# A change to a kernel

A Trainium2 kernel in raw Bass. Each change is traced through the code before it is run; then its result is given, and at the end why.

## The inputs

From the reference program:

~~~python
kernel_name = 'mk_prb_d1_jaxref_r8_2a11e2'
_drawn_inputs = setup_inputs
def setup_inputs(seed: int=0):
    np.random.seed(seed)
    _w = jnp.asarray
    def _L0_attn_setup():
        import jax, jax.numpy as jnp
        import numpy as np
        NUM_HEADS = 16
        def _rope_tables(seq_len, head_dim, dtype):
            pos = jnp.arange(seq_len, dtype=jnp.float32)
            inv = jnp.power(10000.0, -2.0 * jnp.arange(head_dim // 2, dtype=jnp.float32) / head_dim)
            ang = pos[:, None] * inv[None, :]
            cos = jnp.repeat(jnp.cos(ang), 2, axis=-1).astype(dtype)
            sin = jnp.repeat(jnp.sin(ang), 2, axis=-1).astype(dtype)
            return (cos[None, None], sin[None, None])
        def _rotate_half_interleaved(x):
            x2 = jnp.stack([-x[..., 1::2], x[..., ::2]], axis=-1)
            return x2.reshape(x.shape)
        key = jax.random.key(seed)
        k0, k1, k2, k3 = jax.random.split(key, 4)
        B, N, C = (2, 256, 128)
        s = 1.0 / np.sqrt(C)
        return {'x': jax.random.normal(k0, (B, N, C), dtype=jnp.float32), 'Wq': jax.random.normal(k1, (C, C), dtype=jnp.float32) * s, 'Wk': jax.random.normal(k2, (C, C), dtype=jnp.float32) * s, 'Wv': jax.random.normal(k3, (C, C), dtype=jnp.float32) * s}
    _L0_attn_in = _L0_attn_setup()
    def _L0_ffn_setup():
        import jax, jax.numpy as jnp
        import numpy as np
        B, S, E, H, NE, TOP_K = (4, 256, 128, 256, 8, 2)
        key = jax.random.key(seed)
        ks = jax.random.split(key, 5)
        s = 0.02
        return {'x': jax.random.normal(ks[0], (B, S, E), jnp.float32), 'w1': jax.random.normal(ks[1], (NE, E, H), jnp.float32) * s, 'b1': jnp.zeros((NE, H), jnp.float32), 'w2': jax.random.normal(ks[2], (NE, H, H), jnp.float32) * s, 'b2': jnp.zeros((NE, H), jnp.float32), 'w3': jax.random.normal(ks[3], (NE, H, E), jnp.float32) * s, 'b3': jnp.zeros((NE, E), jnp.float32), 'gate_w': jax.random.normal(ks[4], (E, NE), jnp.float32) * s, 'gate_b': jnp.zeros((NE,), jnp.float32)}
    _L0_ffn_in = _L0_ffn_setup()
    _d = {'L0_attn_x': _L0_attn_in['x'], 'L0_attn_Wq': _L0_attn_in['Wq'], 'L0_attn_Wk': _L0_attn_in['Wk'], 'L0_attn_Wv': _L0_attn_in['Wv'], 'L0_ffn_w1': _L0_ffn_in['w1'], 'L0_ffn_b1': _L0_ffn_in['b1'], 'L0_ffn_w2': _L0_ffn_in['w2'], 'L0_ffn_b2': _L0_ffn_in['b2'], 'L0_ffn_w3': _L0_ffn_in['w3'], 'L0_ffn_b3': _L0_ffn_in['b3'], 'L0_ffn_gate_w': _L0_ffn_in['gate_w'], 'L0_ffn_gate_b': _L0_ffn_in['gate_b']}
    _x0 = _d['L0_attn_x']
    _d['L0_attn_x'] = jax.random.normal(jax.random.fold_in(jax.random.key(seed), 1), (4, 1024, 128), dtype=_x0.dtype)
    del _x0
    return _d
def setup_inputs(seed=0):
    import zlib
    import numpy as np
    out = dict(_drawn_inputs(seed))
    spreads = {'L0_ffn_b1': (0.0, 0.8),
     'L0_ffn_b2': (0.0, 0.8),
     'L0_ffn_b3': (0.0, 0.333),
     'L0_ffn_gate_b': (0.0, 0.47)}
    factors = {'L0_ffn_w1': 8.0, 'L0_ffn_w2': 8.0, 'L0_ffn_w3': 8.0, 'L0_ffn_gate_w': 2.893}
    for name, (base, spread) in spreads.items():
        noise = np.random.default_rng([zlib.crc32(name.encode()), seed]).standard_normal(out[name].shape)
        drawn = base * np.exp(spread * noise) if base else spread * noise
        out[name] = jnp.asarray(drawn.astype(out[name].dtype))
    for name, factor in factors.items():
        out[name] = (out[name] * factor).astype(out[name].dtype)
    return out
~~~

## The kernel

This version passes the check below. Parts that the changes do not touch are left out, as marked.

~~~python
# ... lines 1 to 3 stand in the diff
F32 = mybir.dt.float32
F32R = mybir.dt.float32r
I32 = mybir.dt.int32
U32 = mybir.dt.uint32
ACT = mybir.ActivationFunctionType
ALU = mybir.AluOpType
AX = mybir.AxisListType
P = 128
B, N, C = 4, 1024, 128
H, D = 16, 8
HG = 4
G = H // HG
STEPS = B * G
TILES = B * N // P
BT = N // P
HALF = N // 2
MT = N // P
SCALE = float(D) ** -0.5
EPS = 1e-5
E_, HID = 8, 256
ST = 128
UNIT_ROOM = (2 * B * N + E_ * (ST - 1)) // ST
PAIRS = B * N // ST
SINGLES = UNIT_ROOM - 2 * PAIRS
SLOT_TILES = PAIRS + SINGLES
# ... lines 29 to 31 left out
UNITS = 2 * MT * 2
BLOCKS = 2 * MT
HALF_GROUPS = -(-MT * HG // 3)
GROUPS = 2 * HALF_GROUPS
KEYS_READ = HALF_GROUPS + (MT * HG // 2 - 1) // 3 + 1
GROUP_RING = 4
SCORE_RING = 3
PROB_RING = 4
SPLIT = 9
GROUPED = 2
GATHER = 5
SAFE_SCORE = 60.0
ROWS = 4 * D
# ... lines 45 to 57 left out
def heads_of(g):
    r = g % HALF_GROUPS
    return [divmod(n, HG) for n in range(3 * r, min(3 * r + 3, MT * HG))]
def block_ending_in(g):
    for mt, h in heads_of(g):
        if h == HG - 1:
            return g // HALF_GROUPS * MT + mt
# ... lines 65 to 71 stand in the diff
TURN_PLACES = (1, MT // 2)
WIN = 16
JOB_PLACE = {1: 0, 3: 2, 5: 4, 7: 5, 9: 6, 12: 8, 14: 10, 16: 12, 18: 13, 20: 14}
def value_tiles(b, n):
    return range(3 * n, min(3 * n + 3, BT)) if b == 0 else range(2 * n, 2 * n + 2)
def plan_jobs():
    turns = {BLOCKS * t + TURN_PLACES[t >= GROUPED]: ("turn", t - 1) for t in range(1, SPLIT)}
# ... lines 79 to 87 left out
        for half in range(2):
# ... lines 89 to 94 left out
        for part in range(2):
# ... lines 96 to 98 left out
    jobs.update((divmod(n, BLOCKS), job) for n, job in turns.items())
# ... lines 100 to 108 left out
def aux_of_turn(t, half=0):
    if isinstance(t, int) and t < SPLIT:
        return AUX[("turn", t)]
    return t + (len(AUX) - SPLIT + half)
def build(nc, x, Wq, Wk, Wv, w1, b1, w2, b2, w3, b3, gw, gb, rope_cos, rope_sin, consts, out):
    ctx = ExitStack()
    with ctx:
        def sb(name, shape, dt=F32):
            return ctx.enter_context(nc.sbuf_tensor(name, shape, dt))
# ... lines 118 to 129 left out
        ident, before, ones = cst[:, 0:P], cst[:, P:2 * P], cst[:, 2 * P:3 * P]
# ... lines 131 to 134 left out
        k_st = sb("k_st", [P, N], F32R)
        q_st = sb("q_st", [P, N], F32R)
        v_rows = sb("v_st", [P, MT * HG * 32 + WIN])
        v_st = v_rows[:, 0:MT * HG * 32].rearrange("p (m h w) -> p m h w", m=MT, h=HG)
        probs = sb("probs", [P, PROB_RING, HG, HALF])
# ... lines 140 to 156 left out
        bound_row = sb("bound_row", [1, 2])
        flag_i = sb("flag_i", [1, 1], I32)
        stats = sb("stats", [P, TILES, 6])
        mean = sb("mean", [P, TILES])
        std = sb("std", [P, 4, TILES])
        rt = sb("rt", [P, 12, TILES, E_])
        rs = sb("rs", [P, 8, TILES])
# ... lines 164 to 169 stand in the diff
            if g % 4 < 2:
                return squares[:, g % 4, :]
            return attn_all[:, STEPS - 8 + 2 * (g % 4):STEPS - 6 + 2 * (g % 4)].rearrange("p t k c -> p (t k c)")
        def low(g):
            return parts[:, g % 4, (2, 1)[g % 2], :]
        work = sb("work", [P, 9 * 1024])
        def part(lo, size):
            return work[:, lo:lo + size]
# ... lines 178 to 185 left out
        xs_sb = part(2048, 1024).rearrange("p (q n) -> p q n", q=4)
        xsT = part(3072, 512).rearrange("p (a n) -> p a n", a=2)
        h1, h2 = (part(lo, 1024).rearrange("p (a k n) -> p a k n", a=2, k=2) for lo in (3584, 4608))
        y_sb = part(5632, 512).rearrange("p (a k c) -> p a k c", a=2, k=2)
        b3_sb = part(6144, E_ * C).rearrange("p (e c) -> p e c", e=E_)
# ... lines 191 to 196 stand in the diff
        score_ps = [bank(2 * k, 2) for k in range(SCORE_RING)]
        o_ps, aux_ps = bank(6), bank(7)
        proj_ps = [bank(2, 2), bank(4, 2)]
        v0_ps = [bank(6), bank(7)]
        def score_slot(j, pair):
# ... lines 202 to 207 stand in the diff
        h1_ps, h2_ps = [bank(2), bank(5)], [bank(3), bank(4)]
        names = """x_loaded0 x_loaded0b x_loaded1 x_loaded2 x_loaded3 small_loaded gate_loaded rope_loaded0 rope_loaded1 bias_loaded
            wT_made wT_copied stats_made std_made rows_made batch_rows_made trans_done xnT0_made proj_done proj_read
            rot_made0 rot_made1 hi_made0 hi_made1 again_made0 again_made1 lo_made0 lo_made1 sq_made0 sq_made1 parts_stored0 parts_stored1 parts_stored2 parts_stored3
# ... lines 212 to 218 stand in the diff
            fb_loaded fb_v_loaded fb_scores fb_max fb_shift fb_exp fb_turned fb_copied fb_pv fb_chain fb_normed fb_ready fb_stored""".split()
        S = {n: sem(n) for n in names}
        parts_stored, rot_made, hi_made, again_made, lo_made, sq_made, y_stored, xs_in, rope_loaded, exchanged = (
            [S[f"{n}{k}"] for k in range(4 if n in ("parts_stored", "xs_in") else 2)] for n in ("parts_stored", "rot_made", "hi_made", "again_made", "lo_made", "sq_made", "y_stored",
# ... lines 223 to 225 left out
        def _(sp):
# ... lines 227 to 229 left out
            for m in range(2):
# ... lines 231 to 233 left out
                if m == 0:
# ... lines 235 to 237 left out
                    sp.dma_start(wvg[:, C:VG], gw).then_inc(S["gate_loaded"], 16)
                    sp.dma_start(gbias[:], gb.rearrange("(a e) -> a e", a=1).partition_broadcast(P)).then_inc(S["gate_loaded"], 16)
                    sp.dma_start(x_all[:, BT:2 * BT, :], xv[:, 1]).then_inc(S["x_loaded1"], 16)
            for b in range(2, B):
                sp.dma_start(x_all[:, b * BT:(b + 1) * BT, :], xv[:, b]).then_inc(S[f"x_loaded{b}"], 16)
# ... lines 243 to 295 left out
            for t in range(SPLIT):
                for j in range(BLOCKS):
# ... lines 298 to 310 left out
                    if t == 1 and 2 <= j < 2 + ZERO_PIECES:
                        r = j - 2
                        sp.wait_ge(S["scores_done"], t * UNITS + 2 * j)
# ... lines 314 to 321 left out
                    if t * BLOCKS + j == EXPERT_LOADS[0]:
                        for u in range(2):
                            sp.wait_ge(hi_made[u], 2 * B)
                            sp.wait_ge(sq_made[u], 2 * B)
                        sp.dma_start(b3_sb.rearrange("p e c -> p (e c)"),
                                     b3.rearrange("(a e) c -> a (e c)", a=1).partition_broadcast(P)).then_inc(S["bias_loaded"], 16)
                        for k in range(4):
                            sp.wait_ge(parts_stored[k], 16 * B)
                    if t * BLOCKS + j in EXPERT_LOADS:
                        sp.wait_ge(S["scores_done"], group_units(t) + j * GROUPS // BLOCKS)
                        load_expert(EXPERT_LOADS.index(t * BLOCKS + j))
                    if (t, j) == (SPLIT - 1, MT + 2):
                        sp.wait_ge(S["aux_read"], AUX[("bound",)] + 1)
                        sp.wait_ge(S["x_scattered"], 16 * 2 * TILES)
                        for n in range(-2, 2):
                            load_rows(0, n, True)
            sp.wait_ge(S["scores_done"], group_units(SPLIT))
            load_half(k_st, k_d, SPLIT, 1, S["kb_loaded"])
            load_half(q_st, q_d, SPLIT, 1, S["q1_loaded"])
            for n in range(2, CYCLE):
                load_rows(0, n)
            with sp.Fori(1, CYCLES) as i:
                for n in range(CYCLE):
# ... lines 345 to 355 stand in the diff
            for n, (tile, tiles) in enumerate([(b * BT, BT) for b in range(B - 1)] + [((B - 1) * BT, BT // 2), (TILES - BT // 2, BT // 2)]):
                sp.wait_ge(S["out_ready"], n + 1)
                sp.dma_start(ov[:, tile // BT, tile % BT:tile % BT + tiles, :], xn_all[:, tile:tile + tiles, :]).then_inc(S["out_stored"], 16)
            with sp.If(sp.value_load(flag_i[0:1, 0:1], min_val=0, max_val=1)):
                for t in range(STEPS):
                    sp.wait_ge(S["fb_normed"], t * (HG * MT) + 1)
# ... lines 362 to 364 left out
                sp.wait_ge(S["out_stored"], 16 * (B + 1))
                for b in range(B):
                    sp.wait_ge(S["fb_ready"], b + 1)
                    sp.dma_start(ov[:, b], xn_all[:, b * BT:(b + 1) * BT, :]).then_inc(S["fb_stored"], 16)
                sp.wait_ge(S["fb_stored"], 16 * B)
            sp.wait_ge(S["out_stored"], 16 * (B + 1))
        @block.gpsimd
        def _(pool):
# ... lines 373 to 378 stand in the diff
                u = g % 2
                if g >= 2:
                    pool.wait_ge(lo_made[u], g // 2)
                    pool.wait_ge(again_made[u], g // 2)
                    pool.wait_ge(sq_made[u], g // 2)
                nc.gpsimd.tensor_tensor(rot[:, u, :], t_cos[:, u, :], t_sin[:, u, :], ALU.add).then_inc(rot_made[u], 1)
                pool.wait_ge(rot_made[u], g // 2 + 1)
            def low_part(g):
                u = g % 2
                pool.wait_ge(hi_made[u], g // 2 + 1)
                nc.gpsimd.tensor_tensor(low(g), rot[:, u, :], high(g).bitcast(F32), ALU.subtract).then_inc(lo_made[u], 1)
# ... lines 390 to 409 left out
            def block_done(n):
                pool.wait_ge(S["pv_done"], BLOCKS + n)
# ... lines 412 to 451 left out
        def _(act):
# ... lines 453 to 502 left out
            def group_exps(t, phase, first=False):
                for g in range(GROUPS):
                    if isinstance(t, int) and (t, g) == ROUTE_EXP:
                        act.wait_ge(S["max_made"], 1)
                        nc.scalar.activation(rt[:, 1], rt[:, 0], ACT.Exp).then_inc(S["exp_made"], 1)
                    act.wait_ge(S["scores_done"], group_units(t) + (g + 1))
                    if g >= GROUP_RING:
                        act.wait_ge(S["pv_done"], t * BLOCKS + (BLOCKS + blocks_full(g - GROUP_RING)))
                    elif first:
                        act.wait_ge(S["pv_done"], t * BLOCKS + BLOCKS)
                    elif isinstance(t, int) and t == GROUPED:
                        act.wait_ge(S["pv_done"], t * BLOCKS + (BLOCKS - PROB_RING + (3 * g + 2) // HG + 1))
                    else:
                        act.wait_ge(S["pv_done"], t * BLOCKS + blocks_full(g - GROUP_RING + GROUPS))
                    size = len(heads_of(g))
                    nc.scalar.activation(group_probs(phase, g)[:, 0:size, :],
                                         group_slot(g)[:, 0:size * HALF].rearrange("p (h n) -> p h n", n=HALF),
                                         ACT.Exp, scale=SCALE).then_inc(S["exp_done"], 1)
# ... lines 521 to 523 left out
            def gelus(i, tile):
                j, units = slot_tile(i, tile)[0:2]
                rows, par = slice(0, units * ST), tile % 2
                for n, (ready, signal, src, dst) in enumerate((("l1_done", "g1_done", h1_ps, h1), ("l2_done", "g2_done", h2_ps, h2))):
                    for k in range(2):
                        act.wait_ge(S[ready], j * 2 + (k + 1))
                        nc.scalar.activation(dst[:, par, k, rows], src[k][:, rows], ACT.Gelu, bias=b12_st[:, par, n, k:k + 1])\
                            .then_inc(S[signal], 1)
            gelus(0, -2)
            gelus(0, -1)
            with act.Fori(0, CYCLES) as i:
                for n in range(CYCLE):
# ... lines 536 to 545 stand in the diff
                    for n in range(HG * MT):
                        act.wait_ge(S["fb_shift"], t * (HG * MT) + (n + 1))
                        nc.scalar.activation(probs[:, 0, 0:2, :].rearrange("p h n -> p (h n)"), score_ps[0], ACT.Exp,
                                             scale=SCALE, bias=fb[:, 1:2]).then_inc(S["fb_exp"], 1)
        @block.vector
        def _(dve):
# ... lines 552 to 557 left out
            def statistics(lo, hi):
                for k in range(lo, hi):
                    if k == BT // 2:
                        dve.wait_ge(S["x_loaded0b"], 16)
                    if k % BT == 0:
                        dve.wait_ge(S[f"x_loaded{k // BT}"], 16)
                    nc.vector.bn_stats(stats[:, k, :], x_all[:, k, :]).then_inc(S["dve_pro_chain"], 1)
                dve.wait_ge(S["dve_pro_chain"], hi)
# ... lines 566 to 572 left out
                nc.vector.tensor_scalar(std[:, 1, t], std[:, 0, t], EPS, None, ALU.add).then_inc(S["stats_made"], 1)
# ... lines 574 to 599 left out
            def turn_parts(g):
# ... lines 601 to 609 left out
                nc.vector.tensor_tensor(t_sin[:, u, :], proj_ps[u][:, HALF:N], sin_sb[:, cols], ALU.mult).then_inc(S["proj_read"], 1)
            def rotate_first_queries():
                dve.wait_ge(S["proj_read"], 2)
                nc.vector.tensor_tensor(rot[:, 1, :], t_cos[:, 1, :], t_sin[:, 1, :], ALU.add).then_inc(rot_made[1], 1)
                dve.wait_ge(hi_made[1], 1)
# ... lines 615 to 621 stand in the diff
            def gate_logits(b, n, src):
                lo, tiles = value_tiles(b, n)[0], len(value_tiles(b, n))
                return nc.vector.tensor_tensor(logits[:, b * BT + lo:b * BT + lo + tiles, :],
                                               src[:, 0:tiles * VG].rearrange("p (m w) -> p m w", w=VG)[:, :, C:VG],
                                               gbias[:].rearrange("p (a e) -> p a e", a=1).to_broadcast([P, tiles, E_]), ALU.add)
# ... lines 627 to 637 left out
            def peak(b):
                dve.wait_ge(S["aux_done"], AUX[("norm", b)] + 1)
                nc.vector.tensor_reduce(peaks[:, b:b + 1], aux_ps, AX.X, ALU.max).then_inc(S["aux_read"], 1)
# ... lines 641 to 647 left out
            def copy_rows(b, half):
                dve.wait_ge(S["aux_done"], AUX[("rows", b, half)] + 1)
                nc.vector.tensor_copy(xnT[:, b, half * HALF:(half + 1) * HALF], aux_ps).then_inc(S["aux_read"], 1)
            def copy_values(b, n):
                lo, tiles = value_tiles(b, n)[0], len(value_tiles(b, n))
# ... lines 653 to 656 left out
                gate_logits(b, n, aux_ps).then_inc(S["aux_read"], 1)
            def plain_part(g, part):
                u, m = g % 2, g // 2 % 2
                lo = part * (HALF // 2)
                cols = slice(m * HALF + lo, m * HALF + lo + HALF // 2)
                dve.wait_ge(S["aux_done"], AUX[("plain", g, part)] + 1)
# ... lines 663 to 670 left out
            def join_parts(g, stage):
                u = g % 2
                if stage == 0:
                    dve.wait_ge(exchanged[u], 32 * (g // 2 - 1))
                    nc.vector.tensor_tensor(rot[:, u, :], t_cos[:, u, :], t_sin[:, u, :], ALU.add).then_inc(rot_made[u], 1)
# ... lines 676 to 678 left out
                elif stage == 1:
                    dve.wait_ge(hi_made[u], g // 2 + 1)
                    nc.vector.tensor_tensor(low(g), rot[:, u, :], high(g).bitcast(F32), ALU.subtract).then_inc(lo_made[u], 1)
                    nc.vector.tensor_copy(high(g, 1), high(g)).then_inc(again_made[u], 1)
                else:
# ... lines 684 to 690 stand in the diff
                dve.wait_ge(S["aux_done"], aux_of_turn(t, n) + 1)
                o = aux_ps.rearrange("p (k h s d) -> p s (k h) d", h=HG, s=2, d=WIN)
                for s in halves:
                    ins = nc.vector.reciprocal(o_rec[:, s], o[:, s, :, D:D + 1].rearrange("p a b -> p (a b)"))
                ins.then_inc(S["norm_chain"], 1)
                dve.wait_ge(S["norm_chain"], t * 1 + (1 + n))
                for s in halves:
                    ins = nc.vector.tensor_tensor(attn_all[:, bass.ds(t, 1), 4 * s:4 * s + 4, :].rearrange("p a k (h d) -> p (a k h) d", d=D),
                                                  o[:, s, :, 0:D], o_rec[:, s].rearrange("p (a b) -> p a b", b=1).to_broadcast([P, 4 * HG, D]),
                                                  ALU.mult)
                ins.then_inc(S["aux_read"], 1)
                dve.wait_ge(S["aux_read"], aux_of_turn(t, n) + 1)
            def per_tile(a):
                return a.rearrange("p (k a) -> p k a", a=1).to_broadcast([P, TILES, E_])
            def route(n):
# ... lines 706 to 713 left out
                if n == 0:
                    dve.wait_ge(S["aux_read"], AUX[("values", B - 1, BT // 2 - 1)] + 1)
                    link(nc.vector.tensor_reduce(rs[:, 0], logits[:], AX.X, ALU.max))
                    nc.vector.tensor_tensor(rt[:, 0], logits[:], per_tile(rs[:, 0]), ALU.subtract).then_inc(S["max_made"], 1)
# ... lines 718 to 812 left out
                nc.vector.tensor_scalar(flag_i[:], bound_row[:, 1:2], -1.0, 1.0, ALU.mult, ALU.add).then_inc(S["flag_made"], 1)
# ... lines 814 to 837 left out
            def finish_y(i, n, first=False):
                j, units = slot_tile(i, n)[0:2]
                par = n % 2
# ... lines 841 to 892 left out
            def expert_turn(i, n, first=False):
                j, _, _, place = slot_tile(i, n)
                par = n % 2
# ... lines 896 to 913 left out
            def combine(i, tiles=GATHER):
                if isinstance(i, int):
                    dve.wait_ge(S["gathered"], 32 * (GATHER * i + tiles))
                else:
                    dve.wait_ge(S["gathered"], i * (32 * GATHER) + 32 * GATHER)
                for c in range(2):
                    for k in range(tiles):
                        tile = bass.ds(i * GATHER + k, 1)
                        xt = x_all[:, tile, :].rearrange("p a c -> p (a c)")
                        ins = nc.vector.scalar_tensor_tensor(xt, gath[:, GATHER * c + k, :], gates[:, tile, c], xt, ALU.mult, ALU.add)
                    done = "combined" if c else "comb_chain"
                    ins.then_inc(S[done], 1)
                    dve.wait_ge(S[done], i * 1 + 1)
            def finish_rows(tile, tiles):
                b, k = tile // BT, tile % BT
# ... lines 929 to 947 stand in the diff
            finish_rows((B - 1) * BT + BT // 2, BT // 2).then_inc(S["out_ready"], 1)
            dve.wait_ge(S["flag_made"], 1)
            with dve.If(dve.value_load(flag_i[0:1, 0:1], min_val=0, max_val=1)):
                dve.sem_inc(S["fb_normed"], 1)
                with dve.Fori(0, STEPS) as t:
                    nc.vector.tensor_copy(v_st[:, :, :, WIN:WIN + D], v_all[:, bass.ds(t, 1), :, :].rearrange("p a m (h d) -> p (a m) h d", d=D))\
                        .then_inc(S["fb_v_loaded"], 1)
                    for n in range(HG * MT):
                        h, nt = divmod(n, MT)
                        dve.wait_ge(S["fb_scores"], t * (HG * MT) + (n + 1))
                        nc.vector.tensor_reduce(fb[:, 0:1], score_ps[0], AX.X, ALU.max).then_inc(S["fb_max"], 1)
                        dve.wait_ge(S["fb_max"], t * (HG * MT) + (n + 1))
                        nc.vector.tensor_scalar(fb[:, 1:2], fb[:, 0:1], -SCALE, None, ALU.mult).then_inc(S["fb_shift"], 1)
                        dve.wait_ge(S["fb_turned"], t * (HG * MT) + (n + 1))
                        nc.vector.tensor_copy(probs[:, 1, 0:2, :].rearrange("p h n -> p (h n)"), score_ps[1]).then_inc(S["fb_copied"], 1)
                        dve.wait_ge(S["fb_pv"], t * (HG * MT) + (n + 1))
                        nc.vector.reciprocal(fb[:, 2:3], o_ps[:, WIN + D:WIN + D + 1]).then_inc(S["fb_chain"], 1)
                        dve.wait_ge(S["fb_chain"], t * (HG * MT) + (n + 1))
                        nc.vector.tensor_scalar(attn_all[:, bass.ds(t, 1), nt, h * D:(h + 1) * D].rearrange("p a c -> p (a c)"),
                                                o_ps[:, WIN:WIN + D], fb[:, 2:3], None, ALU.mult).then_inc(S["fb_normed"], 1)
                dve.wait_ge(S["fb_normed"], STEPS * HG * MT + 1)
                dve.wait_ge(S["out_stored"], 16 * (B + 1))
                for b in range(B):
                    finish_rows(b * BT, BT).then_inc(S["fb_ready"], 1)
        @block.tensor
        def _(pe):
            pe.sem_inc(S["pv_done"], BLOCKS)
# ... lines 975 to 1017 left out
            def free_aux(n):
                pe.wait_ge(S["aux_read"], n)
# ... lines 1020 to 1026 left out
            def project(g, part):
                b, lo = g // 4, g // 2 % 2 * HALF + part * (HALF // 2)
# ... lines 1029 to 1042 left out
            def scores(t, j, first=False):
                half, mt = divmod(j, MT)
                if first and isinstance(t, int) and t == 0:
                    pe.wait_ge(S["k00_loaded"], 16)
                if (j == 0 and not (first and t == 0)) or (isinstance(t, int) and (t, j) == (0, 1)):
                    pe.wait_ge(S["ka_loaded"], t * 16 + 16)
                if j == 0:
                    pe.wait_ge(S["q0_loaded"], t * 16 + 16)
                if j == 4:
                    pe.wait_ge(S["kb_loaded"], t * 16 + 16)
                if j == MT:
                    pe.wait_ge(S["q1_loaded"], t * 16 + 16)
                if j >= 1:
                    pe.wait_ge(S["exp_done"], t * UNITS + (2 * j - 1))
                elif not first:
                    pe.wait_ge(S["exp_done"], t * UNITS - 1)
                for h in range(HG):
# ... lines 1060 to 1062 left out
                    if h % 2:
                        ins.then_inc(S["scores_done"], 1)
            def v_window(mt, h, half):
                lo = (mt * HG + h) * 32 + (WIN if half == 0 else 0)
                return v_rows[:, lo:lo + 32]
            def values(t, j, first=False):
                half, mt = divmod(j, MT)
                pe.wait_ge(S["exp_done"], t * UNITS + (2 * j + 2))
                if j in (0, 4):
                    pe.wait_ge(S["v_loaded"], t * 2 + (j // 4 + 1))
                if j == 0 and not first:
                    pe.wait_ge(S["o_copied"], t)
                for h in range(HG):
# ... lines 1076 to 1082 stand in the diff
                    ins = nc.tensor.transpose(aux_ps[:, k * P:(k + 1) * P], o_sb[:, k * P:(k + 1) * P], ident)
                ins.then_inc(S["aux_done"], 1)
            def layer1(i, n):
                j, units = slot_tile(i, n)[0:2]
# ... lines 1087 to 1100 left out
            def layer3(i, n):
                j, units = slot_tile(i, n)[0:2]
                par = n % 2
# ... lines 1104 to 1111 left out
            def extra_piece(t, j):
                job = JOBS.get((t, j), ("none",))
                if job[0] == "rows":
                    turn_batch_rows(job[1], job[2])
                elif job[0] == "values":
                    free_aux(AUX[job])
                    project_values(job[1], job[2], aux_ps).then_inc(S["aux_done"], 1)
                elif job[0] == "plain":
                    project(job[1], job[2])
                elif job[0] == "norm":
                    norm(job[1])
                elif job[0] == "turn":
                    turn(job[1])
                elif job[0] == "count":
# ... lines 1126 to 1132 stand in the diff
                    pe.wait_ge(S["ka_loaded"], t * 16 + 16)
                    pe.wait_ge(S["q0_loaded"], t * 16 + 16)
                if half == 0 and (MT // 2, 0) in pairs:
# ... lines 1136 to 1187 stand in the diff
            scores(0, 0, first=True)
            for t in range(GROUPED):
                for j in range(BLOCKS):
                    if j < BLOCKS - 1:
# ... lines 1192 to 1203 left out
            pe.wait_ge(S["exp_done"], group_units(SPLIT) - 1)
# ... lines 1205 to 1218 left out
                        layer3(i - 1, CYCLE - 1)
                    layer2(i, n)
            layer1(CYCLES, 0)
            layer3(CYCLES - 1, CYCLE - 1)
# ... lines 1223 to 1237 stand in the diff
                free_aux(STEPS + 1 + len(AUX) - SPLIT)
                with pe.Fori(0, STEPS) as t:
                    pe.wait_ge(S["fb_loaded"], t * 64 + 64)
                    pe.wait_ge(S["fb_v_loaded"], t + 1)
                    for n in range(HG * MT):
                        h, nt = divmod(n, MT)
                        pe.wait_ge(S["fb_normed"], t * (HG * MT) + (n + 1))
# ... lines 1245 to 1248 left out
                        pe.wait_ge(S["fb_exp"], t * (HG * MT) + (n + 1))
# ... lines 1250 to 1253 left out
                        pe.wait_ge(S["fb_copied"], t * (HG * MT) + (n + 1))
# ... lines 1255 to 1296 left out
~~~

## The check

Each version is built for the chip and then run in the instruction-level simulator with its race detector on. The run must end, and the outputs must be finite and agree with the reference within bounds. A version can fail by a data race, a semaphore race, a deadlock, NaN or inf, wrong values, a read of memory that it has not written, or a refusal by the build. The simulator fills memory that was never written with NaN and refuses most reads of bytes that still belong to an earlier tile.

## Change 1, to the kernel above

~~~diff
--- before.py
+++ after.py
@@ -1,3 +1,4 @@
+import math
 import concourse.bass as bass
 from concourse import mybir
 from contextlib import ExitStack
@@ -65,7 +66,23 @@
     return None
 def blocks_full(g):
     return g // HALF_GROUPS * MT + heads_of(g)[-1][0] + 1
+LATE_ITEMS = [(0, mt, h) for mt in range(MT) for h in range(HG)] + [(1, mt, h) for mt in range(1, MT) for h in range(HG)]
+LATE_GROUPS = len(LATE_ITEMS) // 3
+LATE_BLOCKS = [(0, mt) for mt in range(MT)] + [(1, mt) for mt in range(1, MT)]
+HELP_AT = 2
+HELP_HEADS = (0, 3, 2, 1)
+HELP_VALUES = 17
+EXP_COEFFS = (-7.287735462188721, 41.80864715576172, -180.93753051757812, 522.0867309570312, -753.2122192382812)
+EXP_SHIFT = 6.62434696468868
+EXP_MAGIC = 1.5 * 2 ** 23 + 127 + 256
+def late_ending(g):
+    ends = [n for n in range(len(LATE_BLOCKS)) if (HG * n + HG - 1) // 3 == g]
+    return ends[0] if ends else None
+def late_sums(n):
+    return n + 1 + (late_ending(HELP_VALUES) <= n)
 def group_units(t):
+    if not isinstance(t, int) or t > SPLIT:
+        return t * LATE_GROUPS + (SPLIT * (GROUPS - LATE_GROUPS) + GROUPED * (UNITS - GROUPS))
     if isinstance(t, int) and t < GROUPED:
         return t * UNITS
     return t * GROUPS + GROUPED * (UNITS - GROUPS)
@@ -164,6 +181,7 @@
         rcmp = sb("rcmp", [P, 40, E_])
         r8 = sb("r8", [P, 12, E_])
         fb = sb("fb", [P, 4])
+        exp_bias = sb("exp_bias", [P, 1])
         def high(g, copy=0):
             return parts[:, g % 4, (0, (1, 2)[g % 2])[copy], :]
         def square_of(g):
@@ -191,6 +209,7 @@
         b3_st = part(7168, 2 * C).rearrange("p (a c) -> p a c", a=2)
         b12_st = part(7424, 8).rearrange("p (a l h) -> p a l h", a=2, l=2)
         gath = part(0, 2 * GATHER * C).rearrange("p (k c) -> p k c", c=C)
+        he_s, he_t, he_g, he_p = (part(2 * GATHER * C + 3 * HALF * k, 3 * HALF) for k in range(4))
         ps = ctx.enter_context(nc.psum_tensor("ps", [P, 4096], F32))
         def bank(k, n=1):
             return ps[:, 512 * k:512 * (k + n)]
@@ -202,6 +221,9 @@
             return score_ps[1 + j % 2 if pair else 0]
         def group_slot(g):
             return bank(3 * (g % 2), 3)
+        def late_probs(g):
+            return probs[:].rearrange("p a h n -> p (a h) n")[:, 3 * (g % GROUP_RING):3 * (g % GROUP_RING) + 3, :]
+        help_probs = probs[:, PROB_RING - 1]
         def group_probs(phase, g):
             return probs[:].rearrange("p a h n -> p (a h) n")[:, 3 * ((2 * phase + g) % GROUP_RING):3 * ((2 * phase + g) % GROUP_RING) + 3, :]
         y_ps = [bank(k, 2).rearrange("p (k c) -> p k c", k=2) for k in (6, 0)]
@@ -212,7 +234,7 @@
             exchanged0 exchanged1 parts_cleared k00_loaded v0_done v0_copied v0_read aux_done aux_read dve_chain dve_pro_chain
             max_made exp_made masks_made routed zero_made x_zeroed x_scattered
             st_init ka_loaded kb_loaded q0_loaded q1_loaded v_loaded scores_done exp_done pv_done
-            o_copied norm_chain flag_made
+            o_copied norm_chain flag_made bias_made help_scored help_read help_chain help_made help_exp
             w_loaded wa_made wb_made xs_in0 xs_in1 xs_in2 xs_in3 xsT_made
             l1_done l2_done l3_done g1_done g2_done y_made y_stored0 y_stored1
             gathered combined comb_chain out_ready out_stored
@@ -345,11 +367,11 @@
                     load_rows(i, n)
             load_rows(CYCLES, 0)
             for t in range(SPLIT, STEPS - 1):
-                sp.wait_ge(S["scores_done"], group_units(t) + HALF_GROUPS)
+                sp.wait_ge(S["scores_done"], group_units(t) + (LATE_ITEMS.index((0, MT - 1, HG - 1)) // 3 + 1))
                 load_half(q_st, q_d, t + 1, 0, S["q0_loaded"])
-                sp.wait_ge(S["scores_done"], group_units(t) + KEYS_READ)
+                sp.wait_ge(S["scores_done"], group_units(t) + (LATE_ITEMS.index((1, MT // 2 - 1, HG - 1)) // 3 + 1))
                 load_half(k_st, k_d, t + 1, 0, S["ka_loaded"])
-                sp.wait_ge(S["scores_done"], group_units(t) + GROUPS)
+                sp.wait_ge(S["scores_done"], group_units(t + 1))
                 load_half(k_st, k_d, t + 1, 1, S["kb_loaded"])
                 load_half(q_st, q_d, t + 1, 1, S["q1_loaded"])
             ov = out.rearrange("b (k p) c -> p b k c", p=P)
@@ -373,6 +395,7 @@
             nc.gpsimd.memset(zeros[:], 0.0).then_inc(S["zero_made"], 1)
             nc.gpsimd.memset(v_rows[:], 0.0).then_inc(S["st_init"], 1)
             nc.gpsimd.memset(parts[:, :, 3, :].bitcast(F32), 0.0).then_inc(S["parts_cleared"], 1)
+            nc.gpsimd.memset(exp_bias[:], EXP_SHIFT).then_inc(S["bias_made"], 1)
             pool.wait_ge(S["st_init"], 1)
             nc.gpsimd.memset(v_st[:, :, :, WIN + D:WIN + D + 1], 1.0).then_inc(S["st_init"], 1)
             def rotate(g):
@@ -536,10 +559,24 @@
                     gelus(i, n)
             gelus(CYCLES, 0)
             nc.scalar.activation(fb[:, 3:4], zeros[:, 0:1], ACT.Exp)
-            group_exps(SPLIT, 1, True)
-            with act.Fori((SPLIT + 1) // 2, STEPS // 2) as i:
-                group_exps(i * 2, 0)
-                group_exps(i * 2 + 1, 1)
+            def late_exps(t, first=False):
+                for g in range(LATE_GROUPS):
+                    act.wait_ge(S["scores_done"], group_units(t) + (g + 1))
+                    if g >= GROUP_RING:
+                        act.wait_ge(S["pv_done"], t * BLOCKS + (BLOCKS + late_sums((3 * (g - GROUP_RING) + 2) // HG)))
+                    elif first:
+                        act.wait_ge(S["pv_done"], t * BLOCKS + BLOCKS)
+                    else:
+                        act.wait_ge(S["pv_done"], t * BLOCKS + late_sums((3 * (g - GROUP_RING + LATE_GROUPS) + 2) // HG))
+                    nc.scalar.activation(late_probs(g), group_slot(g).rearrange("p (h n) -> p h n", n=HALF),
+                                         ACT.Exp, bias=exp_bias[:], scale=SCALE).then_inc(S["exp_done"], 1)
+                    if g == HELP_AT + 5:
+                        act.wait_ge(S["help_scored"], (t - SPLIT) * HG + HG)
+                        nc.scalar.activation(help_probs[:, 0, :], aux_ps, ACT.Exp, bias=exp_bias[:], scale=SCALE).then_inc(S["help_exp"], 1)
+            act.wait_ge(S["bias_made"], 1)
+            late_exps(SPLIT, True)
+            with act.Fori(SPLIT + 1, STEPS) as t:
+                late_exps(t)
             act.wait_ge(S["flag_made"], 1)
             with act.If(act.value_load(flag_i[0:1, 0:1], min_val=0, max_val=1)):
                 with act.Fori(0, STEPS) as t:
@@ -615,7 +652,8 @@
                 nc.vector.tensor_tensor(low(1), rot[:, 1, :], high(1).bitcast(F32), ALU.subtract).then_inc(lo_made[1], 1)
             def load_v(t, part, first=False):
                 if not first:
-                    dve.wait_ge(S["pv_done"], t * BLOCKS + (3 * BLOCKS // 4 if part == 0 else BLOCKS))
+                    quarter = late_sums(LATE_BLOCKS.index((1, MT // 2 - 1))) if t > SPLIT else 3 * BLOCKS // 4
+                    dve.wait_ge(S["pv_done"], t * BLOCKS + (quarter if part == 0 else BLOCKS))
                 nc.vector.tensor_copy(v_st[:, 4 * part:4 * part + 4, :, WIN:WIN + D],
                                       v_all[:, bass.ds(t, 1), 4 * part:4 * part + 4, :].rearrange("p a m (h d) -> p (a m) h d", d=D)
                                       ).then_inc(S["v_loaded"], 1)
@@ -684,7 +722,7 @@
                     dve.wait_ge(S["aux_done"], AUX[("norm", g // 4 - 1)] + 1)
                     nc.vector.tensor_tensor(square_of(g), rot[:, u, :], rot[:, u, :], ALU.mult).then_inc(sq_made[u], 1)
             def copy_o(t, half=1):
-                dve.wait_ge(S["pv_done"], t * BLOCKS + (BLOCKS + (half + 1) * MT))
+                dve.wait_ge(S["pv_done"], t * BLOCKS + (2 * BLOCKS if half else BLOCKS + MT))
                 nc.vector.tensor_copy(o_sb[:], o_ps).then_inc(S["o_copied"], 1)
             def normalise(t, halves=(0, 1)):
                 n = halves[0] if len(halves) == 1 else 0
@@ -929,19 +967,52 @@
                 def rows(a):
                     return a[:, tile:tile + tiles, :].rearrange("p k (g c) -> p g k c", g=G)
                 return nc.vector.tensor_tensor(rows(xn_all), rows(x_all), attn_all[:, b * G:(b + 1) * G, k:k + tiles, :], ALU.add)
-            with dve.Fori(SPLIT, STEPS - 1) as t:
+            def read_help(t):
+                for k in range(3):
+                    dve.wait_ge(S["help_scored"], (t - SPLIT) * HG + k + 1)
+                    nc.vector.tensor_scalar(he_s[:, k * HALF:(k + 1) * HALF], aux_ps, SCALE / math.log(2), None, ALU.mult)\
+                        .then_inc(S["help_read"], 1)
+            def help_exps(t, lo=0, hi=8):
+                for k in range(lo, hi):
+                    if k == 0:
+                        dve.wait_ge(S["help_read"], (t - SPLIT) * 3 + 3)
+                        ins = nc.vector.tensor_scalar(he_t, he_s, EXP_MAGIC, None, ALU.add)
+                    elif k == 1:
+                        ins = nc.vector.scalar_tensor_tensor(he_g, he_t, EXP_MAGIC, he_s, ALU.subtract, ALU.subtract)
+                    elif k == 2:
+                        ins = nc.vector.tensor_scalar(he_s.bitcast(I32), he_t.bitcast(I32), 23, None, ALU.logical_shift_left)
+                    elif k < 7:
+                        ins = nc.vector.scalar_tensor_tensor(he_p, he_g if k == 3 else he_p, EXP_COEFFS[k - 3], he_g, ALU.add, ALU.mult)
+                    else:
+                        nc.vector.scalar_tensor_tensor(help_probs[:, 1:HG, :].rearrange("p h n -> p (h n)"), he_p, EXP_COEFFS[4], he_s,
+                                                       ALU.add, ALU.mult).then_inc(S["help_made"], 1)
+                        return
+                    ins.then_inc(S["help_chain"], 1)
+                    dve.wait_ge(S["help_chain"], (t - SPLIT) * 7 + k + 1)
+            finished = {11: 0, 13: 1, 14: 2}
+            dve.wait_ge(S["x_scattered"], 16 * 2 * TILES)
+            for t in range(SPLIT, STEPS - 1):
+                read_help(t)
+                if t == SPLIT:
+                    for par in range(2):
+                        dve.wait_ge(y_stored[par], 16 * ((SLOT_TILES + 1 - par) // 2))
+                help_exps(t)
+                if t > SPLIT:
+                    normalise(t - 1)
+                combine(t - SPLIT)
+                if t in finished:
+                    finish_rows(finished[t] * BT, BT).then_inc(S["out_ready"], 1)
                 load_v(t + 1, 0)
-                combine(t - SPLIT)
                 copy_o(t)
                 load_v(t + 1, 1)
-                normalise(t)
             last = STEPS - 1
+            read_help(last)
+            help_exps(last, 0, 4)
+            normalise(last - 1)
             copy_o(last, 0)
+            help_exps(last, 4)
             normalise(last, (0,))
             combine(last - SPLIT, TILES - GATHER * (last - SPLIT))
-            dve.wait_ge(S["x_scattered"], 16 * 2 * TILES)
-            for b in range(B - 1):
-                finish_rows(b * BT, BT).then_inc(S["out_ready"], 1)
             finish_rows((B - 1) * BT, BT // 2).then_inc(S["out_ready"], 1)
             copy_o(last, 1)
             normalise(last, (1,))
@@ -1076,7 +1147,9 @@
                     ins = nc.tensor.matmul(o_ps[32 * h:32 * h + 32, :], v_window(mt, h, half),
                                            probs[:, j % PROB_RING, h, :], start=(j == 0), stop=(j == BLOCKS - 1))
                 ins.then_inc(S["pv_done"], 1)
-            def turn(t, half=0):
+            def turn(t, half=0, helped=False):
+                if helped:
+                    pe.wait_ge(S["help_exp"], t - (SPLIT - 2))
                 free_aux(aux_of_turn(t, half))
                 pe.wait_ge(S["o_copied"], t + (half + 1))
                 for k in range(4):
@@ -1126,7 +1199,7 @@
                     count_tokens()
                 elif job[0] == "bound":
                     turn_bound()
-            def group_scores(t, g, first=False):
+            def group_scores(t, g):
                 half = g // HALF_GROUPS
                 pairs = heads_of(g)
                 if g == 0:
@@ -1136,52 +1209,106 @@
                     pe.wait_ge(S["kb_loaded"], t * 16 + 16)
                 if g == HALF_GROUPS:
                     pe.wait_ge(S["q1_loaded"], t * 16 + 16)
-                if g >= 2 or not first:
-                    pe.wait_ge(S["exp_done"], group_units(t) + (g - 1))
+                pe.wait_ge(S["exp_done"], group_units(t) + (g - 1))
                 for n, (mt, h) in enumerate(pairs):
                     ins = nc.tensor.matmul(group_slot(g)[:, n * HALF:(n + 1) * HALF],
                                            k_st[32 * h:32 * h + ROWS, mt * P:(mt + 1) * P],
                                            q_st[32 * h:32 * h + ROWS, half * HALF:(half + 1) * HALF], start=True, stop=True)
                 ins.then_inc(S["scores_done"], 1)
-            def group_values(t, j, phase, apart=False):
+            def group_values(t, j, phase):
                 half, mt = divmod(j, MT)
                 last = [g for g in range(GROUPS) if block_ending_in(g) == j][0]
                 pe.wait_ge(S["exp_done"], group_units(t) + (last + 1))
                 if j in (0, 4):
                     pe.wait_ge(S["v_loaded"], t * 2 + (j // 4 + 1))
-                begins, ends = (mt == 0, mt == MT - 1) if apart else (j == 0, j == BLOCKS - 1)
+                if j == 0:
+                    pe.wait_ge(S["o_copied"], t)
+                for h in range(HG):
+                    g, n = divmod(HG * mt + h, 3)
+                    ins = nc.tensor.matmul(o_ps[32 * h:32 * h + 32, :], v_window(mt, h, half),
+                                           group_probs(phase, half * HALF_GROUPS + g)[:, n, :], start=(j == 0), stop=(j == BLOCKS - 1))
+                ins.then_inc(S["pv_done"], 1)
+            def step(t, phase, last=False, joined=False):
+                for g in range(GROUPS):
+                    if g < GROUPS - 1:
+                        group_scores(t, g + 1)
+                    elif not last:
+                        group_scores(t + 1, 0)
+                    if g in JOB_PLACE:
+                        extra_piece(t, JOB_PLACE[g])
+                    if g > 0:
+                        j = block_ending_in(g - 1)
+                        if j is not None:
+                            group_values(t, j, phase)
+                    elif not joined:
+                        group_values(t - 1, BLOCKS - 1, 1 - phase)
+            def late_scores(t, g, first=False):
+                items = LATE_ITEMS[3 * g:3 * g + 3]
+                if g == 0:
+                    pe.wait_ge(S["ka_loaded"], t * 16 + 16)
+                    pe.wait_ge(S["q0_loaded"], t * 16 + 16)
+                if (0, MT // 2, 0) in items:
+                    pe.wait_ge(S["kb_loaded"], t * 16 + 16)
+                if g >= 2 or not first:
+                    pe.wait_ge(S["exp_done"], group_units(t) + (g - 1))
+                for n, (half, mt, h) in enumerate(items):
+                    ins = nc.tensor.matmul(group_slot(g)[:, n * HALF:(n + 1) * HALF],
+                                           k_st[32 * h:32 * h + ROWS, mt * P:(mt + 1) * P],
+                                           q_st[32 * h:32 * h + ROWS, half * HALF:(half + 1) * HALF], start=True, stop=True)
+                ins.then_inc(S["scores_done"], 1)
+            def help_scores(t, k):
+                if k == 0:
+                    pe.wait_ge(S["q1_loaded"], t * 16 + 16)
+                    free_aux(aux_of_turn(t - 1))
+                else:
+                    pe.wait_ge(S["help_read"], (t - SPLIT) * 3 + k)
+                h = HELP_HEADS[k]
+                nc.tensor.matmul(aux_ps, k_st[32 * h:32 * h + ROWS, 0:P], q_st[32 * h:32 * h + ROWS, HALF:N],
+                                 start=True, stop=True).then_inc(S["help_scored"], 1)
+            def late_values(t, n, apart=False):
+                half, mt = LATE_BLOCKS[n]
+                pe.wait_ge(S["exp_done"], group_units(t) + ((HG * n + HG - 1) // 3 + 1))
+                if n in (0, 4):
+                    pe.wait_ge(S["v_loaded"], t * 2 + (n // 4 + 1))
+                begins, ends = (n in (0, MT), n in (MT - 1, len(LATE_BLOCKS) - 1)) if apart else (n == 0, n == len(LATE_BLOCKS) - 1)
                 if begins:
                     pe.wait_ge(S["o_copied"], t + half)
                 for h in range(HG):
-                    g, n = divmod(HG * mt + h, 3)
-                    ins = nc.tensor.matmul(o_ps[32 * h:32 * h + 32, :], v_window(mt, h, half),
-                                           group_probs(phase, half * HALF_GROUPS + g)[:, n, :], start=begins, stop=ends)
+                    g, k = divmod(HG * n + h, 3)
+                    ins = nc.tensor.matmul(o_ps[32 * h:32 * h + 32, :], v_window(mt, h, half), late_probs(g)[:, k, :], start=begins, stop=ends)
                 ins.then_inc(S["pv_done"], 1)
-            def step(t, phase, first=False, last=False, joined=False):
-                for g in range(GROUPS):
-                    if g < GROUPS - 1:
-                        group_scores(t, g + 1, first=(first and g == 0))
+            def help_values(t):
+                pe.wait_ge(S["help_exp"], t - (SPLIT - 1))
+                pe.wait_ge(S["help_made"], t - (SPLIT - 1))
+                for h in range(HG):
+                    ins = nc.tensor.matmul(o_ps[32 * h:32 * h + 32, :], v_window(0, h, 1), help_probs[:, (HELP_HEADS.index(h) + 1) % HG, :],
+                                           start=False, stop=False)
+                ins.then_inc(S["pv_done"], 1)
+            def late_step(t, first=False, last=False):
+                for g in range(LATE_GROUPS):
+                    if g < LATE_GROUPS - 1:
+                        late_scores(t, g + 1, first=(first and g == 0))
                     elif not last:
-                        group_scores(t + 1, 0)
+                        late_scores(t + 1, 0)
                     if first and g == 0:
                         pe.wait_ge(S["y_made"], SLOT_TILES + 2)
                     if first and g < 2:
                         for _ in range(WARM_LATE[g]):
                             nc.tensor.matmul(aux_ps[:, 0:HALF // 2], zeros[:, 0:P], zeros[:], start=True, stop=True)
-                    if isinstance(t, int) and t < SPLIT:
-                        if g in JOB_PLACE:
-                            extra_piece(t, JOB_PLACE[g])
-                    else:
-                        if g == 5 and not first:
-                            turn(t - 1)
-                        if g == HALF_GROUPS + 5 and last:
-                            turn(t, 0)
+                    if HELP_AT <= g < HELP_AT + HG:
+                        help_scores(t, g - HELP_AT)
+                    if g == HELP_AT + 7 and not first:
+                        turn(t - 1, 0, True)
+                    if g == 13 and last:
+                        turn(t, 0)
+                    if g == HELP_VALUES:
+                        help_values(t)
                     if g > 0:
-                        j = block_ending_in(g - 1)
-                        if j is not None:
-                            group_values(t, j, phase, apart=(last and t == STEPS - 1))
-                    elif not first and not joined:
-                        group_values(t - 1, BLOCKS - 1, 1 - phase)
+                        n = late_ending(g - 1)
+                        if n is not None:
+                            late_values(t, n, last)
+                    elif not first:
+                        late_values(t - 1, len(LATE_BLOCKS) - 1)
             for _ in range(WARM_AGAIN):
                 nc.tensor.matmul(bank(0), zeros[:, 0:P], xnT[:, 0, 0:HALF], start=True, stop=True)
             pe.wait_ge(S["proj_read"], 4)
@@ -1223,15 +1350,13 @@
             layer2(CYCLES, 0)
             pe.wait_ge(S["g1_done"], 2 * SLOT_TILES)
             pe.wait_ge(S["y_made"], SLOT_TILES + 1)
-            group_scores(SPLIT, 0, first=True)
+            late_scores(SPLIT, 0, first=True)
             layer3(CYCLES, 0)
-            step(SPLIT, 1, first=True)
-            with pe.Fori((SPLIT + 1) // 2, STEPS // 2 - 1) as i:
-                step(i * 2, 0)
-                step(i * 2 + 1, 1)
-            step(STEPS - 2, 0)
-            step(STEPS - 1, 1, last=True)
-            group_values(STEPS - 1, BLOCKS - 1, 1, apart=True)
+            late_step(SPLIT, first=True)
+            with pe.Fori(SPLIT + 1, STEPS - 1) as t:
+                late_step(t)
+            late_step(STEPS - 1, last=True)
+            late_values(STEPS - 1, len(LATE_BLOCKS) - 1, True)
             turn(STEPS - 1, 1)
             pe.wait_ge(S["flag_made"], 1)
             with pe.If(pe.value_load(flag_i[0:1, 0:1], min_val=0, max_val=1)):
~~~

### Trace

1. Hunks, in order.
- Constants: 60 `LATE_ITEMS` (half 0: 8 tiles × 4 heads; half 1: tiles 1..7), `LATE_GROUPS` 20, 15 `LATE_BLOCKS`, `late_ending`, `late_sums`, a late branch in `group_units`.
- SBUF: `exp_bias` [P,1]; `he_s/he_t/he_g/he_p` in `work`; `late_probs` (head slots 0-11 of `probs`), `help_probs` (12-15).
- Semaphores: `bias_made help_scored help_read help_chain help_made help_exp`.
- SP: thresholds of the q/k reloads.
- Pool: memset of `exp_bias`.
- ACT: `late_exps`, plus one exp from `aux_ps` (bank 7).
- DVE: the `load_v` threshold, `copy_o`, `read_help`, `help_exps`, an unrolled late loop, `finish_rows` moved.
- PE: `late_scores`, `help_scores`, `late_values`, `help_values`, `late_step`; `turn` gains `helped`.

2. Counts. `group_units(9)` = 9·22+20 = 218, and the late branch at 9 would give 180+38 = 218, so the two meet. `late_ending` is (4n+3)//3: blocks 0..14 end in groups 1,2,3,5,6,7,9,10,11,13,14,15,17,18,19. `late_ending(17)` = 12, so `late_sums(n)` = n+1 for n ≤ 11 and n+2 after. On PE, block 11 is issued at g=16, `help_values` at g=17, block 12 at g=18. Each step therefore gives 12 + 1 + 3 = 16 `pv_done`, and the help sum is the 13th. Step t starts at 16+16t: 160 for t=9.

3. Probability ring. At g ≥ 4 ACT waits for the block holding the last item of group g-4. For g=0..3 of t=10 it waits 160 + late_sums(12,13,14,14) = 174,175,176,176, matching blocks of step 9. Block 14 of step 9 is issued at g=0 of step 10, after `late_scores(10,1)`, which needs only group 19 of step 9 to be exponentiated. No cycle. Score banks: `late_scores` waits `group_units(t) + (g - 1)`, so group g-2 has been read from the same three banks.

4. Bank 7. Can `help_scores(t,0)` overwrite an unread turn? At t=10 `free_aux(aux_of_turn(t - 1))` waits for len(AUX) reads, which includes turn 8; turn 9 comes later, at g=9. At t=9 it waits only for the index of turn 8, but PE has already passed `y_made >= SLOT_TILES + 2`, and the DVE's `normalise(8)` ends in its own `aux_read` wait. The exact place of that call is left out; nothing printed contradicts the order.
Heads 1..3 wait `help_read` (t-9)·3+k. The fourth head is read by ACT; `turn(t-1, 0, True)` waits `help_exp` ≥ (t-1)-7 = t-8, exactly this step's count. At t=9 `help_values` waits `help_exp` ≥ 1 before the next write. Closed.

5. The exponential on DVE. `EXP_MAGIC` is 1.5·2^23+383; the low nine bits of the sum shifted by 23 give -2^n, because 256 lands on the sign bit. The chain builds g^5 - 7.29g^4 + 41.8g^3 - 180.9g^2 + 522.1g - 753.2, and times -2^n this is 753.2·e^s. `exp_bias` 6.62434 is ln 753.2, so ACT and DVE use one scale, which normalisation removes. Each link waits on `help_chain` (seven a step). One PSUM tensor input in `read_help`; the rest is SBUF. Legal.

6. Scratch overlap. `he_s` 1280-2816, `he_t` to 4352, `he_g` to 5888, `he_p` to 7424. `y_sb` at 5632-6144 meets `he_g` and `he_p`; `y_stored` is waited before `help_exps` at t=9. `b12_st` starts at 7424. `he_s` is first written after `help_scored`, behind all expert matmuls in PE order. Closed.

7. Reloads of q and k. (0,7,3) is item 31, group 10, wait of 11. (1,3,3) is item 43, group 14, wait of 15. The help matmuls on key tile 0 run at g=2..5, issued before those groups; the Trainium skill says matmuls complete in program order. The q half-1 reload waits for the whole step. Closed.

8. The values operand. Who may overwrite key tile 0's values, and when? The help sum reads `v_window(0, h, 1)`, columns 0..127 of `v_rows`, at `pv_done` position 13. The writer is `load_v(t + 1, 0)`, on `v_st[:, 0:4, :, WIN:WIN + D]`, which covers mt=0, columns 16..23 of each head's 32: the same bytes.
Its wait: `quarter = late_sums(LATE_BLOCKS.index((1, MT // 2 - 1)))`. (1,3) has index 8+2 = 10, `late_sums(10)` = 11. For `load_v(10, 0)` the threshold is 160+11 = 171. `help_values(9)` makes 173.
The old order ended the use of tiles 0..3 with block (1,3). Now tile 0 of half 1 is used later, behind blocks (1,4) and then the help sum, so 171 does not cover it.

9. Can another edge close it? Before `load_v(t + 1, 0)` the DVE runs `help_exps(t)`, `normalise(t - 1)` (a turn issued at g=9), `combine` (waits `gathered`) and perhaps `finish_rows`. None waits for anything PE does at g=17. `copy_o(t)`, which waits for the full 2·BLOCKS, comes after `load_v(t + 1, 0)`. From the other side, `help_values` waits `help_exp` and `help_made`, both earlier than the load. So the DVE write and PE read are unordered for t=9..14. If the write comes first, the help sum also mixes next step's values.

10. Remaining places. `load_v(t+1, 1)` follows `copy_o(t)`; safe. `help_probs` rewritten at t+1: the DVE has passed `copy_o(t)`, and ACT at g=7 has waited for a block of the new step; safe. Last step: `copy_o(last, 0)` waits for 8 sums, half 1 starts at block 8 after `o_copied` 16, and the help sum adds with `start=False`; `help_exps(last, 4)` precedes `normalise(last, (0,))`, so no cycle. `finish_rows` at t=11, 13, 14 follows 15, 25, 30 combined tiles against 8, 16, 24 needed.

11. One fault stands: `load_v(t + 1, 0)` is released at 11 sums while the 13th still reads those bytes. It exists on every late step up to 14, first at t=9, and no deadlock or build fault was found ahead of it. Wrong values could follow, but the race detector should report the unordered pair on `v_st` first. The forecast is a data race between the vector copy and the help matmul.

Verdict before the run: it fails with a data race (chance of passing: 4 in 100).

### Result

The version failed with a data race.

~~~text
RaceCondition: Single-core race (core 0)
WRITE(v_st) without proper synchronization with prior op READ(v_st) which is PE instruction #1822, but this WRITE is only synchronized with PE instructions through #1818.
Prior Instruction I-8458 :  PE Matmult wait:S[help_made]>=1 out=[dt.float32@ps_set+3072:[[4096, 32], [1, 512]]] in=[dt.float32@probs_set+6656:[[8192, 128], [1, 512]], dt.float32@v_st_set:[[1040, 128], [1, 32]]] start_tensor_calc=False stop_tensor_calc=False tile_size=(128, 32) tile_position=(0, 0) 
Current Instruction I-5174 : DVE TensorCopy wait:S[pv_done]>=171 out=[dt.float32@v_st_set+16:[[1040, 128], [32, 16], [1, 8]]] in=[dt.float32@v_all_set+2560:[[4096, 128], [1, 128]]]  update:S[v_loaded]++1
~~~

## Trying a fix

Steps 8 and 9 of the trace found this fault: the TensorCopy's wait of 171 is 160 + 11 of `load_v(10, 0)`, while the unsynchronised Matmult, waiting for `help_made`, belongs to `help_values(9)`, which completes sum 173. A repair must make `quarter` count that 13th sum.

~~~diff
--- before.py
+++ after.py
@@ -653,5 +653,5 @@
             def load_v(t, part, first=False):
                 if not first:
-                    quarter = late_sums(LATE_BLOCKS.index((1, MT // 2 - 1))) if t > SPLIT else 3 * BLOCKS // 4
+                    quarter = late_ending(HELP_VALUES) + 1 if t > SPLIT else 3 * BLOCKS // 4
                     dve.wait_ge(S["pv_done"], t * BLOCKS + (quarter if part == 0 else BLOCKS))
                 nc.vector.tensor_copy(v_st[:, 4 * part:4 * part + 4, :, WIN:WIN + D],
~~~

`late_ending(17)` is 12, so the first threshold becomes 160 + 13 = 173, reached by the last help matmul and therefore after blocks 8 to 11 too. The wait adds no cycle: `help_values` needs `help_exp` and `help_made`, both ahead of the load, and the next step's first sum is the first to need the new values. A later fault, hidden by this early race, or a value error in the vector exponential is the remaining risk; the printed waits show neither. Chance of passing: 86 in 100.

The patched version passed the check.

The run confirms that the wait for 13 sums removes the reported race and that no other fault shows in the simulator; the patched version was not run on a chip. The patch cures the fault with no more order than the help sum needs. It gives up the overlap of this copy with the help sum, for tiles 1..3 too. The printed code shows no other fault to mend. The "must" before the patch is too strong: a help sum issued before block (1,3), with the threshold counting both, would be covered too.

## Why change 1 failed

The rule that decides the case is from the code: the count that releases an overwrite must cover the last reader of the bytes, wherever the sum order places it, unless another wait, an explicit drain or something else orders that reader before the overwrite.

Before the change `3 * BLOCKS // 4` = 12 sums ended with block (1,3), after which nothing in the step read tiles 0..3.

A chip can be harmed: the Trainium skill's architecture page says engines run in parallel and order only through semaphores, so the help sum can take the next step's values (not run).

The trace in hindsight. Step 8 decided it, and steps 2 and 9 hold with it: on recount (4 · 12 + 3) // 3 = 51 // 3 = 17, so `late_ending(17)` is 12 and the help sum follows twelve block sums.

Three steps lean on unprinted lines. Step 4 says the place of `normalise(8)` is left out. Step 9 takes `combine`'s `gathered` wait to order nothing at g=17, though the gather's own lines are left out; the message settles that for t=9. Step 6 says "Closed", but the use of `work` columns 1280-2048 before the help scratch is not printed; the pass of the patched version shows no fault there in the simulator.

To carry over. When a change moves one consumer of a buffer later in an engine's order, recount the threshold that releases each overwrite of that buffer against the new last reader's place in the count. Here the values of key tile 0 needed 13 sums, not the 11 of the last ordinary block.
